# A change to a kernel

A Trainium2 kernel in Tile for eight cores. Each change is traced through the code before it is run; then its result is given, and at the end why.

## The reference

~~~python
import numpy as np
import jax
import jax.numpy as jnp
def _softmax(x, axis=-1):
    return jax.nn.softmax(x, axis=axis)
def _gelu(x):
    return jax.nn.gelu(x, approximate=True)
def _silu(x):
    return jax.nn.silu(x)
def _sigmoid(x):
    return jax.nn.sigmoid(x)
def _layernorm(x, axis=-1, eps=1e-05):
    m = jnp.mean(x, axis=axis, keepdims=True)
    v = jnp.var(x, axis=axis, keepdims=True)
    return (x - m) / jnp.sqrt(v + eps)
def _scatter_add(tgt, idx, src, axis=0):
    return tgt.at[idx].add(src)
def _segment_sum(src, seg, n):
    return jax.ops.segment_sum(src, seg, n)
kernel_name = 'mk_rec_standalone_d1_rec_r8_3a3ae0'
def setup_float32(seed: int=0):
    np.random.seed(seed)
    _w = jnp.asarray
    def _rec_inputs():
        import jax
        import jax.numpy as jnp
        _rk = jax.random.key(0)
        r_x0 = -9.80646e-05 + 1.00041 * jax.random.normal(jax.random.fold_in(_rk, 1), (2048, 128), jnp.float32)
        r_x = 0.00222621 + 0.99962 * jax.random.normal(jax.random.fold_in(_rk, 2), (2048, 128), jnp.float32)
        return (r_x0, r_x)
    r_x0, r_x = _rec_inputs()
    def _L0_rec_setup():
        import jax, jax.numpy as jnp
        import numpy as np
        B, FIELD, H_PREV, H_NEXT = (512, 128, 128, 256)
        key = jax.random.key(0)
        k0, k1, k2, k3 = jax.random.split(key, 4)
        x0 = jax.random.normal(k0, (B, FIELD), dtype=jnp.float32)
        x = jax.random.normal(k1, (B, H_PREV), dtype=jnp.float32)
        fan_in = H_PREV * FIELD
        bound = 1.0 / np.sqrt(fan_in)
        W = jax.random.uniform(k2, (H_NEXT, FIELD, H_PREV), dtype=jnp.float32, minval=-bound, maxval=bound)
        b = jax.random.uniform(k3, (H_NEXT,), dtype=jnp.float32, minval=-bound, maxval=bound)
        return {'x0': x0, 'x': x, 'W': W, 'b': b}
    _L0_rec_all = _L0_rec_setup()
    _L0_rec_in = {k: v for k, v in _L0_rec_all.items() if k in ('W', 'b')}
    del _L0_rec_all
    return {'r_x0': r_x0, 'r_x': r_x, 'L0_rec_W': _L0_rec_in['W'], 'L0_rec_b': _L0_rec_in['b']}
def reference_float32(r_x0, r_x, L0_rec_W, L0_rec_b):
    import jax
    import jax.numpy as jnp
    def _L0_rec_ref(x0, x, W, b):
        import jax, jax.numpy as jnp
        import numpy as np
        B, FIELD, H_PREV, H_NEXT = (512, 128, 128, 256)
        outer = x0[:, :, None] * x[:, None, :]
        out = jnp.einsum('bfp,ofp->bo', outer, W) + b
        return out[:, :, None]
    y = _L0_rec_ref(r_x0, r_x, L0_rec_W, L0_rec_b)
    return y
_drawn_inputs = setup_float32
def setup_float32(seed=0):
    import zlib
    import numpy as np
    out = dict(_drawn_inputs(seed))
    spreads = {}
    factors = {'L0_rec_b': 7.738}
    for name, (base, spread) in spreads.items():
        noise = np.random.default_rng([zlib.crc32(name.encode()), seed]).standard_normal(out[name].shape)
        drawn = base * np.exp(spread * noise) if base else spread * noise
        out[name] = jnp.asarray(drawn.astype(out[name].dtype))
    for name, factor in factors.items():
        out[name] = (out[name] * factor).astype(out[name].dtype)
    return out
def setup_inputs():
    return {k: jnp.asarray(v).astype(jnp.bfloat16) for k, v in setup_float32(0).items()}
def reference(**inputs):
    out = reference_float32(**{k: v.astype(jnp.float32) for k, v in inputs.items()})
    return jax.tree.map(lambda v: v.astype(jnp.bfloat16), out)
~~~

## The kernel

This version passes the check below.

~~~python
from concourse import mybir
from concourse.libnrt import (
    PhysicalAddress,
    get_dma_mask_from_physical,
    logical_to_physical_core_id,
)
B, F, P, O = 2048, 128, 128, 256
N = 8
BL = B // N
T = BL // 128
EARLY = 16
GRP = 8
SPREADS = [(16, 4), (20, 4)] + [(f, 8) for f in range(24, 128, 8)]
LOADS = [4, 4, 8, 8, 8, 8, 8, 10, 10, 12, 12, 12, 12, 12]
ACCS = [(0, 0, 256), (1, 0, 192), (1, 192, 64)]
BF = mybir.dt.bfloat16
F32 = mybir.dt.float32
E = mybir.EngineType
MUL = mybir.AluOpType.mult
def input_shard_spec():
    rows = (("core_a", "core_b", "hbm"), None)
    return {"r_x0": rows, "r_x": rows}
def steps():
    arrive = []
    t = 1600.0
    for n in LOADS:
        t += max(1180.0, 224.0 * n + 280.0)
        arrive += [t + 700.0] * n
    for f in range(EARLY):
        arrive[f] = max(arrive[f], 3600.0 + 240.0 * f)
    t = 7800.0
    for f, n in SPREADS:
        t += 360.0 + 127.0 * n
        for h in range(f, f + n):
            arrive[h] = max(arrive[h], t + 1000.0)
    order, now, done = [], 3700.0, [0] * len(ACCS)
    while min(done) < F:
        rate = 1.2 if now < 5000.0 else 2.4 if now < 8400.0 else 1.95
        for a, (_, _, cols) in enumerate(ACCS):
            if done[a] < F and arrive[done[a]] <= now:
                order.append((a, done[a]))
                done[a] += 1
                now += cols / rate
                break
        else:
            now += 50.0
    return order
def kernel(tc, ins, outs):
    nc = tc.nc
    x0_d, x_d, w_d, b_d = (
        ins["r_x0"],
        ins["r_x"],
        ins["L0_rec_W"],
        ins["L0_rec_b"],
    )
    out_d = outs[0]
    w_rows = w_d.rearrange("o f p -> o (f p)")
    with (
        tc.sbuf_pool(name="const", bufs=1) as const,
        tc.sbuf_pool(name="wide", bufs=1) as wide,
        tc.sbuf_pool(name="bcp", bufs=3) as bcp,
        tc.psum_pool(name="acc", bufs=1) as accp,
        tc.psum_pool(name="tp", bufs=1) as tpp,
        tc.psum_pool(name="pb", bufs=4) as pbp,
        tc.manual_schedule(engines={E.PE, E.DVE, E.Activation, E.Pool, E.SP}),
    ):
        ident = const.tile([128, 128], BF, name="ident")
        zero = const.tile([128, 512], BF, name="zero")
        xs = const.tile([128, T, P], BF, name="xs")
        x0s = const.tile([128, T, F], BF, name="x0s")
        xT = const.tile([P, BL], BF, name="xT")
        x0T = const.tile([F, BL], BF, name="x0T")
        x0flat = const.tile([128, 32, BL], BF, name="x0flat")
        bias = const.tile([128, O], BF, name="bias")
        dummy = const.tile([128, 2], BF, name="dummy")
        wt, w_of = [], []
        for c, n in enumerate(LOADS):
            wt.append(wide.tile([P, n, O], BF, name=f"w{c}"))
            w_of += [wt[c][:, i, :] for i in range(n)]
        outer = [
            wide.tile([P, GRP, BL], BF, name=f"outer{g}") for g in range(F // GRP)
        ]
        y = [const.tile([128, O], BF, name=f"y{t}") for t in range(T)]
        every = [const.tile([128, N, O], BF, name=f"every{t}") for t in range(T)]
        acc = [
            accp.tile([128, cols], F32, name=f"acc{a}")
            for a, (_, _, cols) in enumerate(ACCS)
        ]
        nc.sync.dma_start(out=xs[:], in_=x_d.rearrange("(q t) p -> q t p", t=T))
        nc.sync.dma_start(out=x0s[:], in_=x0_d.rearrange("(q t) f -> q t f", t=T))
        f = 0
        for c, n in enumerate(LOADS):
            nc.sync.dma_start_transpose(
                out=wt[c][:], in_=w_rows[:, f * P : (f + n) * P]
            )
            f += n
        nc.vector.memset(zero[:], 0.0)
        nc.gpsimd.memset(ident[:], 0.0)
        nc.gpsimd.affine_select(
            out=ident[:],
            in_=ident[:],
            compare_op=mybir.AluOpType.not_equal,
            fill=1.0,
            base=0,
            pattern=[[-1, 128]],
            channel_multiplier=1,
        )
        nc.gpsimd.partition_broadcast(dummy[:], ident[0:1, 0:2])
        tr = tpp.tile([128, 2, BL], BF, name="tr")
        def warm(n, cols):
            spare = pbp.tile([128, 512], F32, name="pb")
            for _ in range(n):
                nc.tensor.matmul(
                    spare[:, 0:cols], zero[:, 0:128], zero[:, 0:cols],
                    start=True, stop=True,
                )
        def spread(f):
            pb = pbp.tile([128, 2, BL], F32, name="pb")
            for i in range(2):
                for t in range(T):
                    nc.tensor.matmul(
                        pb[:, i, t * 128 : (t + 1) * 128],
                        x0s[:, t, f + i : f + i + 1].to_broadcast([128, 128]),
                        ident[:],
                        start=True,
                        stop=True,
                    )
            g, k = divmod(f, GRP)
            src = pb
            if (f // 2) % 2:
                src = bcp.tile([128, 2, BL], BF, name="pbs")
                nc.scalar.copy(src[:], pb[:])
            for h, n in ([(0, 1), (1, 1)] if f == 0 else [(0, 2)]):
                nc.vector.tensor_tensor(
                    outer[g][:, k + h : k + h + n, :],
                    src[:, h : h + n, :],
                    xT[:].unsqueeze(1).to_broadcast([128, n, BL]),
                    MUL,
                )
        def flatten(g):
            nc.gpsimd.dma_start(
                out=x0flat[32 * g : 32 * g + 1, :, :], in_=x0T[32 * g : 32 * g + 32, :]
            )
        warm(7, 256)
        for t in range(T):
            cols = slice(t * 128, (t + 1) * 128)
            nc.tensor.transpose(tr[:, 0, cols], xs[:, t, :], ident[:])
        nc.vector.tensor_copy(xT[:], tr[:, 0, :])
        for f in range(0, 4, 2):
            spread(f)
        for t in range(T):
            cols = slice(t * 128, (t + 1) * 128)
            nc.tensor.transpose(tr[:, 1, cols], x0s[:, t, :], ident[:])
        nc.scalar.copy(x0T[:], tr[:, 1, :])
        flatten(0)
        nc.scalar.dma_start(out=bias[:], in_=b_d[:].partition_broadcast(128))
        for f in range(4, 8, 2):
            spread(f)
        order = steps()
        for n, (a, f) in enumerate(order):
            t, o, cols = ACCS[a]
            if n in (2, 4, 6, 8):
                spread(8 + n - 2)
            if n == 8:
                for h, w in SPREADS:
                    g, m = divmod(h, 32)
                    q, k = divmod(h, GRP)
                    bc = bcp.tile([128, w, BL], BF, name="bc")
                    nc.gpsimd.partition_broadcast(
                        bc[:], x0flat[32 * g : 32 * g + 1, m : m + w, :]
                    )
                    if h == 64:
                        nc.gpsimd.remote_dma_hostgen_rebase()
                    if h in (16, 20, 24):
                        flatten(1 + (h - 16) // 4)
                    nc.vector.tensor_tensor(
                        outer[q][:, k : k + w, :],
                        bc[:],
                        xT[:].unsqueeze(1).to_broadcast([128, w, BL]),
                        MUL,
                    )
            nc.tensor.matmul(
                acc[a][:],
                outer[f // GRP][:, f % GRP, t * 128 : (t + 1) * 128],
                w_of[f][:, o : o + cols],
                start=f == 0,
                stop=f == F - 1,
            )
            if f == F - 1:
                nc.vector.tensor_tensor(
                    y[t][:, o : o + cols],
                    acc[a][:],
                    bias[:, o : o + cols],
                    mybir.AluOpType.add,
                )
        rows = out_d.rearrange("(r q t) o u -> t q r (o u)", r=N, t=T)
        with tc.collective(
            replica_groups=[list(range(N))],
            shared_outs=[e[:] for e in every],
            sems=len(ACCS),
        ) as cc:
            for arm in tc.SwitchCoreId([E.Pool, E.SP]):
                me = arm.logical % N
                base = arm.logical - me
                phys = [
                    logical_to_physical_core_id(base + r, arm.node_id_4)
                    for r in range(N)
                ]
                masks = [get_dma_mask_from_physical(p, phys[0]) for p in phys]
                arrivals = sum(bin(m).count("1") for m in masks[1:])
                root = PhysicalAddress.from_phys(phys[0], node_id=arm.node_id_4)
                if not me:
                    cc.wait_entry_barrier(synchronizes=[e[:] for e in every])
                for a, (t, o, cols) in enumerate(ACCS):
                    if me:
                        cc.remote_dma(
                            every[t][:, me, o : o + cols],
                            y[t][:, o : o + cols],
                            remote_sem=cc.sems[a],
                            pid=root.pnc,
                            routing_id=root.rid,
                            dma_engine_mask=masks[me],
                        )
                    else:
                        cc.wait_inc(cc.sems[a], arrivals, acquire=[every[t][:]])
                        if o + cols == O:
                            nc.sync.dma_start(out=rows[t, :, 0, :], in_=y[t][:])
                            nc.sync.dma_start(
                                out=rows[t, :, 1:, :], in_=every[t][:, 1:, :]
                            )
~~~

## The check

Each version is built for the chip and then run in the instruction-level simulator with its race detector on. The run must end, and the outputs must be finite and agree with the reference within bounds. A version can fail by a data race, a semaphore race, a deadlock, NaN or inf, wrong values, a read of memory that it has not written, or a refusal by the build. The simulator fills memory that was never written with NaN and refuses most reads of bytes that still belong to an earlier tile. Tile gives a tile its slot at its first write; tiles of one tag take their slots in the order in which the code first writes them, while other ready work may be reordered; a deadlock over slots is found when the kernel is built.

## Change 1, to the kernel above

~~~diff
--- before.py
+++ after.py
@@ -10,8 +10,8 @@
 T = BL // 128
 EARLY = 16
 GRP = 8
-SPREADS = [(16, 4), (20, 4)] + [(f, 8) for f in range(24, 128, 8)]
-LOADS = [4, 4, 8, 8, 8, 8, 8, 10, 10, 12, 12, 12, 12, 12]
+SPREADS = [(f, 8) for f in range(16, 128, 8)]
+LOADS = [8, 8, 8, 8, 10, 10, 12, 12, 12, 12, 14, 14]
 ACCS = [(0, 0, 256), (1, 0, 192), (1, 192, 64)]
 BF = mybir.dt.bfloat16
 F32 = mybir.dt.float32
@@ -22,20 +22,20 @@
     return {"r_x0": rows, "r_x": rows}
 def steps():
     arrive = []
-    t = 1600.0
+    t = 2010.0
     for n in LOADS:
-        t += max(1180.0, 224.0 * n + 280.0)
-        arrive += [t + 700.0] * n
+        arrive += [t + 224.0 * n + 900.0] * n
+        t += max(1176.0, 224.0 * n + 280.0)
     for f in range(EARLY):
-        arrive[f] = max(arrive[f], 3600.0 + 240.0 * f)
-    t = 7800.0
+        arrive[f] = max(arrive[f], 4000.0 + 250.0 * f)
+    t = 5400.0
     for f, n in SPREADS:
-        t += 360.0 + 127.0 * n
+        t += 375.0 + 125.0 * n
         for h in range(f, f + n):
-            arrive[h] = max(arrive[h], t + 1000.0)
-    order, now, done = [], 3700.0, [0] * len(ACCS)
+            arrive[h] = max(arrive[h], t + 1300.0)
+    order, now, done = [], 4000.0, [0] * len(ACCS)
     while min(done) < F:
-        rate = 1.2 if now < 5000.0 else 2.4 if now < 8400.0 else 1.95
+        rate = 1.2 if now < 4979.0 else 2.4 if now < 8393.0 else 1.95
         for a, (_, _, cols) in enumerate(ACCS):
             if done[a] < F and arrive[done[a]] <= now:
                 order.append((a, done[a]))
@@ -43,7 +43,7 @@
                 now += cols / rate
                 break
         else:
-            now += 50.0
+            now += 20.0
     return order
 def kernel(tc, ins, outs):
     nc = tc.nc
@@ -137,25 +137,21 @@
                     xT[:].unsqueeze(1).to_broadcast([128, n, BL]),
                     MUL,
                 )
-        def flatten(g):
-            nc.gpsimd.dma_start(
-                out=x0flat[32 * g : 32 * g + 1, :, :], in_=x0T[32 * g : 32 * g + 32, :]
-            )
         warm(7, 256)
         for t in range(T):
             cols = slice(t * 128, (t + 1) * 128)
             nc.tensor.transpose(tr[:, 0, cols], xs[:, t, :], ident[:])
         nc.vector.tensor_copy(xT[:], tr[:, 0, :])
-        for f in range(0, 4, 2):
-            spread(f)
         for t in range(T):
             cols = slice(t * 128, (t + 1) * 128)
             nc.tensor.transpose(tr[:, 1, cols], x0s[:, t, :], ident[:])
         nc.scalar.copy(x0T[:], tr[:, 1, :])
-        flatten(0)
+        nc.scalar.dma_start(
+            out=x0flat[0:128:32, :, :], in_=x0T[:]
+        )
+        for f in range(0, 8, 2):
+            spread(f)
         nc.scalar.dma_start(out=bias[:], in_=b_d[:].partition_broadcast(128))
-        for f in range(4, 8, 2):
-            spread(f)
         order = steps()
         for n, (a, f) in enumerate(order):
             t, o, cols = ACCS[a]
@@ -171,8 +167,6 @@
                     )
                     if h == 64:
                         nc.gpsimd.remote_dma_hostgen_rebase()
-                    if h in (16, 20, 24):
-                        flatten(1 + (h - 16) // 4)
                     nc.vector.tensor_tensor(
                         outer[q][:, k : k + w, :],
                         bc[:],
@@ -223,8 +217,10 @@
                         )
                     else:
                         cc.wait_inc(cc.sems[a], arrivals, acquire=[every[t][:]])
-                        if o + cols == O:
-                            nc.sync.dma_start(out=rows[t, :, 0, :], in_=y[t][:])
-                            nc.sync.dma_start(
-                                out=rows[t, :, 1:, :], in_=every[t][:, 1:, :]
-                            )
+                        nc.sync.dma_start(
+                            out=rows[t, :, 0, o : o + cols], in_=y[t][:, o : o + cols]
+                        )
+                        nc.sync.dma_start(
+                            out=rows[t, :, 1:, o : o + cols],
+                            in_=every[t][:, 1:, o : o + cols],
+                        )
~~~

### Trace

1. The hunks, in order.
 - Constants: SPREADS becomes 14 groups of 8 (f = 16, 24, …, 120). LOADS becomes 12 entries. This alters the shapes of most of the tiles `w0`..`w11`, the tag `bc` and the transposing DMAs.
 - `steps()`: other constants, so another order of the matmuls on `acc0`..`acc2`.
 - Head of the kernel: `flatten` is gone. The `tr[:, 1]` transposes move ahead of `spread(0)` and `spread(2)`. One `nc.scalar.dma_start` fills `x0flat[0:128:32]` from `x0T`.
 - Loop: the three later `flatten` calls are gone.
 - Collective, root arm: output DMAs go out per accumulator, by columns `o : o + cols`, instead of per `t`.

2. Does LOADS still cover 128 fields? 8·4 + 10·2 + 12·4 + 14·2 = 32 + 20 + 48 + 28 = 128. `w_of` therefore has 128 entries, and `f` in the load loop runs 0, 8, 16, 24, 32, 42, 52, 64, 76, 88, 100, 114. The last load takes `w_rows[:, 14592:16384]`, 1792 columns by 256 rows, into `[128, 14, 256]`. Both dimensions are multiples of 16, the dtype is 2 bytes and the destination is SBUF. Weight tiles total 128·256·2 = 64 KiB per partition as before. All transposes remain on SP, so there is one transposing stream; the Trainium skill states that a transpose beside ordinary DMAs needs nothing, which covers the new ACT DMA.

3. SPREADS: BL = 2048/8 = 256, T = 2. A `bc` tile is `[128, 8, 256]` bf16 = 4 KiB, three slots. The previous maximum was also w = 8, so space is unchanged. For h = 16: g = 0, m = 16, q = 2, k = 0; rows 16..23. For h = 64: g = 2, m = 0, q = 8. For h = 120: g = 3, m = 24, q = 15, k = 0, ending at row 32 of 32. Every `outer[2..15]` is written whole by one multiply. `if h == 64` still occurs once, so the rebase stays.

4. Can `steps()` emit a matmul before its `outer` is written in program order? For each accumulator f rises by one at a time, so entry n has f ≤ n. Entries 0 and 1 need f ≤ 1, given by `spread(0)`; entries 2..7 need f ≤ 7, given by spreads 0, 2, 4, 6. At n = 2, 4, 6, 8 the calls are `spread(8)`, `spread(10)`, `spread(12)`, `spread(14)`, completing 8..15. At n = 8 all SPREADS are issued ahead of the matmul. From there any f is covered. The bound holds whatever the timing constants are.

5. Does `steps()` end with complete groups? `arrive` has 128 finite values, idle turns advance `now` by 20, and the loop runs until every `done` is 128. Each accumulator starts at f = 0 and stops at 127. Three acc tiles lie in their own banks, so `start` of one clears no bits of another. PSUM is 3 + 1 + 4 = 8 banks, unchanged.

6. The moved transposes: `tr[:, 1, cols]` now directly follows `nc.vector.tensor_copy(xT[:], tr[:, 0, :])`. Both halves of `tr` are in one bank (2·256·2 = 1 KiB). Is it a bank conflict of TensorE writing while VectorE reads? Both accesses are to the same tile, and Tile serializes two engines on one bank of one tensor, so the transposes wait for the copy. The data of half 0 has been taken by then, and these transposes do not accumulate. The ScalarE copy reads `tr[:, 1]` after the PE writes. No collision follows.

7. Could that order hang? PE: warm, transposes 0, transposes 1 (after DVE's `xT` copy), spreads. DVE's first multiply needs only `xT` and a `pb`. ACT: `x0T` copy, DMA issue waiting for that copy, then `pbs` copies for f = 2, 6, 10, 14. First writes of `pb` in PE order are warm, 0, 2, 4, 6, 8, …; the fifth, f = 6, needs warm's slot, whose users are PE matmuls already issued. Later ones need spreads whose readers stand earlier on DVE or ACT. `pbs` is released by DVE multiplies in the same order. No cycle arises.

8. The new DMA: `out=x0flat[0:128:32, :, :]` is `[4, 32, 256]`; `in_=x0T[:]` is `[128, 256]`. Both hold 32768 elements. In row-major order element (g, m, c) pairs with row 32g + m, column c, exactly what the four `flatten` calls produced. Is the partition step legal? The destination steps partitions only in dim 0, by 32; the source steps partitions only in dim 0 by one. The Trainium skill's DMA rule faults non-leading dims that step partitions, and neither printed side has one. It is a plain copy without cast, legal on ACT's queue. With slowest dims 4 and 128, k = 4; descriptors are far below 65,535.

9. A remaining question is whether the builder accepts unequal ranks and leading sizes. The removed call paired `[1, 32, 256]` with `[32, 256]`, which shows unequal rank accepted, though only with a unit dim. The check inside `dma_start` is not printed, so this stays a risk and not a finding.

10. Who writes `x0flat` before Pool reads it? Pool reads `x0flat[32g : 32g+1, m : m+8]`, g = 0..3, partitions 0, 32, 64, 96: all four are written by the one DMA, issued earlier in code. Tile tracks the tile's write and makes Pool wait for its completion. The removed `flatten` calls carried only their own waits. On `x0T`, the DMA follows the ScalarE write through a tracked dependency. Partitions between the four are never read.

11. Collective. At a = 0: after `cc.sems[0]` reaches `arrivals`, `rows[0, :, 0, 0:256]` and `rows[0, :, 1:, 0:256]` go out. At a = 1: after `cc.sems[1]`, columns 0..191 of `y[1]` and `every[1]`; at a = 2, columns 192..255 after `cc.sems[2]`. Is `every[1]` read while peers still write it? Peers write `every[t][:, me, o : o + cols]` per accumulator with that accumulator's semaphore; the a = 1 read covers only columns counted by sem 1, and those of a = 2 are different bytes. The second `acquire=[every[t][:]]` can at most wait for the earlier output DMA's read, a finite wait. Shapes are `[128, 7, 192]` and `[128, 7, 64]` on both sides.

12. `y[1][:, 0:192]` comes from the a = 1 add on DVE, `y[1][:, 192:]` from the a = 2 add; Tile orders each SP read after its writer. Output columns 0..255 for each t and r are covered once: 256, then 192 + 64. Each semaphore is still waited on once, with the same count.

13. Weighing: no certain fault was met. The riskiest new access is the strided `x0flat[0:128:32]` DMA; its layout is closed by dim 0 being the only partition step and by the equal row-major pairing, leaving only the builder's shape test open. The forecast is a pass, with a build refusal as the most likely alternative.

Verdict before the run: it passes the check (chance of passing: 83 in 100).

### Result

The version passed the check.

## Why change 1 passed

A near version read memory that it had not written, or went out of bounds:

~~~text
concourse.bass_interp.WorkerFailure: Worker process crashed during simulation: 1 (exit code 1), 2 (exit code 1), 3 (exit code 1), 4 (exit code 1), 5 (exit code 1), 6 (exit code 1), 7 (exit code 1), 8 (exit code 1)
Worker 1 raised ValueError: x0T_119: access pattern [[8192, 4], [1, 8192]] at element offset 0, with 2-byte elements, spans bytes [0, 16384) of each partition, counted from the tensor's first byte there, but the tensor's bytes there are [0, 512). On trn2 a run past the end does not wrap into the next partition: it lands on whatever is allocated after the tensor in the same one. Keep the access inside the tensor, or allocate one tensor that covers the whole range
[cut]
~~~

From that version to this one:

~~~diff
--- before.py
+++ after.py
@@ -148,5 +148,5 @@
         nc.scalar.copy(x0T[:], tr[:, 1, :])
         nc.scalar.dma_start(
-            out=x0flat[0:128:32, :, :], in_=x0T[:].rearrange("(g m) b -> g m b", g=4)
+            out=x0flat[0:128:32, :, :], in_=x0T[:]
         )
         for f in range(0, 8, 2):
~~~

The riskiest line is the single DMA that replaces four `flatten` calls: `out=x0flat[0:128:32, :, :], in_=x0T[:]`. The rule, from the Trainium skill's DMA page and repeated by the near version's message, is that an SBUF operand takes its partitions from dim 0 alone; every later dim runs on inside one partition.

The source `x0T[:]` has 128 partitions in dim 0 and 256 elements in each. The destination steps partitions only in dim 0, at 0, 32, 64 and 96, with 32·256 elements along each. Both name 32768 elements, and row-major pairing puts row 32g + m at `x0flat[32g, m, :]`, the place Pool's `partition_broadcast` reads.

The near version wrote `x0T[:].rearrange("(g m) b -> g m b", g=4)`, which puts the 32 partitions of each block into a later dim. The message shows the result: `[[8192, 4], [1, 8192]]` spans 16384 bytes of a partition where `x0T` owns 512 (256 elements of 2 bytes). Dropping the rearrange removes that run past the row.

The rest holds too: `w_of` still has 128 entries, `n` is never below `f` in `order`, and the column-wise output reads of `every[t]` follow the semaphores that count those columns.

On a chip. No chip run of this version is shown, and a pass in the simulator leaves that open.

The trace in hindsight. The forecast was right. Step 8 decided it: partitions step only in dim 0 on both sides, and the order matches the four removed calls. The pass settles step 9's doubt: the builder accepts `[4, 32, 256]` against `[128, 256]`.

Step 11 is false about `y`: it says that "after `cc.sems[0]` reaches `arrivals`, `rows[0, :, 0, 0:256]`" goes out, and puts the columns of `y[1]` after `cc.sems[1]` and `cc.sems[2]` likewise. `cc.wait_inc` executes nothing by default, and `acquire=[every[t][:]]` delays later accesses of `every[t]`; it does not name `y[t]`. The only writer that a `y` DMA must wait for is the DVE add. The finding of step 11 stands, since the `every` reads do wait.

To carry over. When one DMA replaces several that moved a partition block into one partition's row, check on each SBUF side that partitions step only in dim 0, and that both sides list the elements in the same order.
